# A change to a kernel

A Trainium2 kernel in raw Bass. Each change is traced through the code before it is run; then its result is given, and at the end why.

## The inputs

The reference program's inputs, by name, type and shape:

~~~text
x: float32 [16, 1024, 512]
ctx_1024: float32 [16, 64, 512]
fside_Bx16_0: float32 [16, 16]
L0_xattn_ln1_w: float32 [512]
L0_xattn_ln1_b: float32 [512]
L0_xattn_ln2_w: float32 [512]
L0_xattn_ln2_b: float32 [512]
L0_xattn_Wq: float32 [512, 1024]
L0_xattn_Wkv: float32 [512, 2048]
L0_xattn_Wout: float32 [1024, 512]
L0_ffn_weight: float32 [512, 512]
L0_ffn_aux_weight1: float32 [512, 512]
L0_ffn_aux_weight2: float32 [512, 512]
L0_ffn_bias: float32 [512]
~~~

## The kernel

This version passes the check below. Parts that the changes do not touch are left out, as marked.

~~~python
from contextlib import ExitStack
import numpy as np
import concourse.bass as bass
from concourse import mybir
F32 = mybir.dt.float32
F32R = mybir.dt.float32r
ALU = mybir.AluOpType
ACT = mybir.ActivationFunctionType
AX_XY = mybir.AxisListType.XY
P = 128
BANK = 512
EPS = 1e-5
B, ROWS, D = 16, 1024, 512
CTX, H, DH = 64, 16, 64
INNER = H * DH
PAIRS = H // 2
DC = D // P
TPB = ROWS // P
T = B * TPB
RING = 8
SCALE = DH ** -0.5
assert DH == CTX == P // 2 and D == BANK and INNER == 2 * BANK and TPB == 8 == RING
def build(nc, x, x_turned, ctx_rows, fs_cols, ln1_w, ln1_b, ln2_w, ln2_b, wqT, wkv, wout, ffn_wT, aux1T, aux2,
          ffn_bias, ident_in, out):
    p_scratch = nc.dram_tensor("p_scratch", (2, P, INNER), F32, kind="Internal").ap()
# ... lines 26 to 33 left out
    with ExitStack() as ctx:
        def sb(name, cols, dt=F32):
            return ctx.enter_context(nc.sbuf_tensor(name, [P, cols], dt))
        def sem(name):
            return ctx.enter_context(nc.semaphore(name))
# ... lines 39 to 41 left out
        N_hi, N_lo = sb("N_hi", PAIRS * D, F32R), sb("N_lo", PAIRS * D, F32R)
        Wo_hi, Wo_lo = sb("Wo_hi", PAIRS * D, F32R), sb("Wo_lo", PAIRS * D, F32R)
        W3_hi, W3_lo = sb("W3_hi", DC * D, F32R), sb("W3_lo", DC * D, F32R)
        bdv = sb("bdv", PAIRS * 2 * P, F32R)
        wst = [sb(f"wst{i}", 2 * P, F32R) for i in range(2)]
        evac = sb("evac", BANK)
        xT_hi, xT_lo = sb("xT_hi", D, F32R), sb("xT_lo", D, F32R)
        x2T_hi, x2T_lo = sb("x2T_hi", D, F32R), sb("x2T_lo", D, F32R)
# ... lines 50 to 54 left out
        k_raw, k_hi, k_lo = sb("k_raw", BANK), sb("k_hi", BANK, F32R), sb("k_lo", BANK, F32R)
        land = sb("land", BANK)
        p_moved, x2_moved, turned = sb("p_moved", INNER), sb("x2_moved", D), sb("turned", D)
# ... lines 58 to 79 left out
        bq, bn1, bn_w, mv1, mv_w = (take(n) for n in (PAIRS, 6, 6, 2, 8))
# ... lines 81 to 83 left out
        head_ones = bdv[:, 0:P]
        ku_hi, ku_lo = (x2T_hi, x2T_lo), (xT_hi, xT_lo)
        take = carve()
        xr = [take(D) for _ in range(4)]
        S = [take(INNER) for _ in range(2)]
        xT, hid = take(D), take(D)
        bias = take(INNER)
        xr = xr + [take(D) for _ in range(RING - 4)]
# ... lines 92 to 98 stand in the diff
            if not isinstance(n, int) or n > 0:
                eng.wait_ge(s, n)
        def passes(eng, ps, pairs, wait_lo=None, last=True):
            n = 0
            for sh, _, mh, ml in pairs:
                for mv in (mh, ml):
                    mm = eng.matmul(ps, sh, mv, start=(n == 0), stop=False)
                    n += 1
            if wait_lo:
                wait_lo()
            for k, (_, sl, mh, _) in enumerate(pairs):
                mm = eng.matmul(ps, sl, mh, start=False, stop=(k == len(pairs) - 1))
            return mm
        RING_W = 5
        m1_raw = [stage_more[:, i * BANK:(i + 1) * BANK] for i in range(4)] + xr[2:4] + [S[0][:, i * BANK:(i + 1) * BANK] for i in range(2)]
# ... lines 114 to 122 left out
        chunks += [(wk_v[1, k], Wo_hi, Wo_lo, k * 1024, None) for k in range(4)]
# ... lines 124 to 127 left out
        chunks += [(WO[g], Wo_hi, Wo_lo, g * 1024, "k") for g in range(4)]
        CHUNKS = len(chunks)
        turn_bank, prod_ps = banks[0:4], banks[4:8]
        CTX_TILES = B * CTX // P
        pe_steps = [("mix", 0), ("mix", 1), ("turn", 0), ("w3", 0), ("w3", 1), ("turn", 1),
                    ("w3", 2), ("turn", 2), ("w3", 3), ("turn", 3)]
        steps = [("split", 0), ("split", 1), ("stats", 0), ("norm", 0), ("split", 2), ("split", 3),
                 ("center", 4), ("center", 5), ("split", 4), ("a12", 0), ("a12", 1), ("split", 5),
                 ("a12", 2), ("a12", 3), ("turn", 0), ("load", 3), ("stats", 1), ("norm", 1), ("split", 6),
                 ("stats", 2), ("norm", 2), ("w3", 0), ("split", 7), ("w3", 1), ("turn", 1), ("load", 4),
                 ("stats", 3), ("norm", 3), ("split", 8), ("w3", 2), ("turn", 2), ("load", 5), ("split", 9),
                 ("w3", 3), ("turn", 3), ("load", 6), ("stats", 4), ("norm", 4)]
        beside = {0: [("split", 10), ("stats", 5), ("norm", 5)], 1: [("split", 11), ("load", 7), ("stats", 6), ("norm", 6)],
                  2: [("turn", 4), ("stats", 7), ("norm", 7)], 3: [("split", 12)], 4: [("turn", 5)],
                  5: [("turn", 6), ("split", 13)], 6: [("turn", 7)],
# ... lines 143 to 155 left out
        s_const, s_ones, s_ident, s_ln1, s_rows = (sem(n) for n in ("s_const", "s_ones", "s_ident", "s_ln1", "s_rows"))
        s_stage = [sem(f"s_stage{i}") for i in range(RING_W)]
        s_ctx = [sem(f"s_ctx{i}") for i in range(3)]
        CENTERED = {c: n for n, c in enumerate((4, 5, *range(WQ_FIRST, WQ_FIRST + 4)))}
        s_wbn, s_wag, s_wc = sem("s_wbn"), sem("s_wag"), sem("s_wc")
        s_bq, s_fold, s_fac = sem("s_bq"), sem("s_fold"), sem("s_fac")
        s_shi, s_slo = sem("s_shi"), sem("s_slo")
        s_cbn, s_cag, s_cv, s_crs, s_cz, s_czw, s_czb = (sem(n) for n in (
            "s_cbn", "s_cag", "s_cv", "s_crs", "s_cz", "s_czw", "s_czb"))
        s_a12, s_w3, s_turn = ([sem(f"{n}{w}") for w in ("", "_hi", "_lo")] for n in ("s_a12", "s_w3", "s_turn"))
        s_kv, s_kvo = sem("s_kv"), sem("s_kvo")
        s_ku, s_kuh, s_kul, s_kb, s_kbo = (sem(n) for n in ("s_ku", "s_kuh", "s_kul", "s_kb", "s_kbo"))
        s_kbst = [sem(f"s_kbst{i}") for i in range(2)]
        s_kvst = [sem(f"s_kvst{i}") for i in range(2)]
        def evacuated(step, i):
# ... lines 171 to 173 left out
            hi, lo, col = (M1_hi, M1_lo, 2048) if step == "a12" else (W3_hi, W3_lo, 0)
            return [y[:, col + i * D:col + (i + 1) * D] for y in (hi, lo)] + [prod_ps[i][:]]
        sems_of = {"a12": s_a12, "w3": s_w3, "turn": s_turn}
        ctx_t = ctx_rows.rearrange("(n p) d -> n p d", p=P)
        def setup_sp(sp):
            def load_chunk(c):
                at_least(sp, s_slo, c - RING_W + 1)
                dst, src = stage[c % RING_W], chunks[c][0]
                if len(src.shape) == 3:
                    dst = dst.rearrange("p (k n) -> p k n", k=2)
                sp.dma_start(dst, src).then_inc(s_stage[c % RING_W], 16)
            def load_row(row, dst, s):
                sp.dma_start(dst, row.rearrange("(a n) -> a n", a=1).to_broadcast([P, D])).then_inc(s, 16)
            def load_ctx(i):
                sp.dma_start(ctx_in[i % 3], ctx_t[i]).then_inc(s_ctx[i % 3], 16)
            def store_bias(k):
                half, p = k // 8, k % 8
# ... lines 191 to 205 left out
            for step, i in steps:
# ... lines 207 to 218 left out
                if step == "kv":
                    which, half, p = kv_where(i)
                    sp.wait_ge(s_kvo, i + 1)
# ... lines 222 to 261 left out
        def setup_pool(pool):
# ... lines 263 to 267 left out
            for step, i in steps:
# ... lines 269 to 280 left out
                if step == "center":
# ... lines 282 to 285 left out
                    pool.tensor_tensor(rows, rows, means, ALU.subtract).then_inc(s_wc, 1)
                if step == "kv" and i >= 16:
                    k = i - 16
                    pool.wait_ge(s_kuh, k + 1)
                    pool.tensor_tensor(ku_lo[k % 2][:], ku[k % 2], ku_hi[k % 2][:].bitcast(F32), ALU.subtract).then_inc(s_kul, 1)
            pow1(pool, 0)
        def bias_evacuate(act, k):
            act.wait_ge(s_kb, k + 1)
            at_least(act, s_kbst[k % 2], 32 * (k // 2))
            act.copy(bias_out[k % 2], kb_ps[k % 2][:]).then_inc(s_kbo, 1)
        def setup_act(act):
            for step, i in steps:
                if step == "split":
                    _, hi, _, col, gate = chunks[i]
# ... lines 300 to 307 left out
                    act.copy(hi[:, col:col + 1024], stage[i % RING_W]).then_inc(s_shi, 1)
                if step in sems_of:
                    made, to_hi, _ = sems_of[step]
                    hi, _, ps = evacuated(step, i)
                    act.wait_ge(made, i + 1)
                    act.copy(hi, ps).then_inc(to_hi, 1)
                if step == "kv" and i < 16:
                    act.wait_ge(s_kv, i + 1)
                    at_least(act, s_kvst[i % 2], 16 * (i // 2))
                    act.copy(kv_out[i % 2], prod_ps[i % 4][:]).then_inc(s_kvo, 1)
                if step == "kv" and i >= 16:
# ... lines 319 to 321 left out
                    act.copy(ku_hi[k % 2][:], ku[k % 2]).then_inc(s_kuh, 1)
                    if k >= 3:
                        bias_evacuate(act, k - 3)
                if step == "k0":
                    act.wait_ge(s_k0in, 16)
                    act.wait_ge(s_kz, 1)
                    act.copy(k0_diag(0, i), k0_dense(i)).then_inc(s_k0h, 1)
        def setup_dve(dve):
            dve.memset(bdv[:].bitcast(F32), 0.0).then_inc(s_ones, 1)
            dve.wait_ge(s_ones, 1)
            for half in range(2):
                own = slice(half * DH, (half + 1) * DH)
                dve.memset(bdv[own, own].bitcast(F32), 1.0).then_inc(s_ones, 1)
            for step, i in steps:
# ... lines 336 to 343 left out
                if step == "norm":
                    dve.wait_ge(s_crs, i + 1)
                    dve.tensor_scalar(ctx_in[i % 3], ctx_in[i % 3], mv1[:, 0:1], rs1[:, 0:1],
                                      ALU.subtract, ALU.mult).then_inc(s_cz, 1)
                if step == "split":
                    _, hi, lo, col, _ = chunks[i]
                    src = stage[i % RING_W]
                    dve.wait_ge(s_shi, i + 1)
                    dve.tensor_tensor(lo[:, col:col + 1024], src, hi[:, col:col + 1024].bitcast(F32),
                                      ALU.subtract).then_inc(s_slo, 1)
                if step in sems_of:
                    _, to_hi, to_lo = sems_of[step]
                    hi, lo, ps = evacuated(step, i)
                    dve.wait_ge(to_hi, i + 1)
                    dve.tensor_tensor(lo, ps, hi.bitcast(F32), ALU.subtract).then_inc(to_lo, 1)
                if step == "fold":
                    c = WQ_FIRST + i
                    src = stage[c % RING_W]
# ... lines 362 to 393 left out
                if step == "kv" and i >= 16:
                    k = i - 16
                    half, p = k // 8, k % 8
# ... lines 397 to 403 left out
                    dve.wait_ge(s_kvo, i)
# ... lines 405 to 407 left out
                    dve.tensor_tensor(by_batch(kv_out[i % 2]), by_batch(prod_ps[i % 4][:]), of_head(F_fac),
                                      ALU.mult).then_inc(s_kvo, 1)
                if step == "k0":
                    dve.wait_ge(s_k0h, i + 1)
                    dve.tensor_tensor(k0_diag(1, i), k0_dense(i), k0_diag(0, i).bitcast(F32), ALU.subtract).then_inc(s_k0l, 1)
# ... lines 413 to 418 left out
        def setup_pe(pe):
            for step, i in pe_steps:
                if step == "mix":
                    ks = (2 * i, 2 * i + 1)
                    st = lambda y, k: y[:, k * D + m * P:k * D + (m + 1) * P]
                    mo = lambda y, k: y[:, k * D:(k + 1) * D]
# ... lines 425 to 429 left out
                    for m in range(4):
                        for k in ks:
                            pe.matmul(prod_ps[m][:], st(M0_hi, k), mo(M1_lo, k), start=False, stop=False)
                            mm = pe.matmul(prod_ps[m][:], st(M0_lo, k), mo(M1_hi, k), start=False, stop=(k == 3))
                        if i == 1:
                            mm.then_inc(s_a12[0], 1)
                if step == "w3":
# ... lines 437 to 440 left out
                    mo = lambda y, k: y[:, 2048 + k * D:2048 + (k + 1) * D]
                    passes(pe, prod_ps[i][:], [(st(M0_hi, k), st(M0_lo, k), mo(M1_hi, k), mo(M1_lo, k))
                                               for k in range(DC)]).then_inc(s_w3[0], 1)
                if step == "turn":
                    if i == 0:
                        pe.wait_ge(s_ident, 16)
                    at_least(pe, s_turn[2], i - 3)
# ... lines 448 to 451 left out
                if step == "kv":
                    which, half, p = kv_where(i)
# ... lines 454 to 457 left out
                    if i in (0, 8):
                        pe.wait_ge(s_turn[2], 4 + 4 * half)
                    if i < 4:
                        pe.wait_ge(s_w3[2], i + 1)
                    else:
                        pe.wait_ge(s_kvo, i - 3)
                    w = (Wo_hi, Wo_lo) if which else (M0_hi, M0_lo)
                    st = lambda y, k: y[:, k * INNER + p * P:k * INNER + (p + 1) * P]
                    mo = lambda y, k: y[:, k * 1024 + half * BANK:k * 1024 + (half + 1) * BANK]
                    passes(pe, prod_ps[i % 4][:], [(st(w[0], k), st(w[1], k), mo(N_hi, k), mo(N_lo, k))
# ... lines 468 to 470 left out
        two = lambda name: [sem(f"{name}{i}") for i in range(2)]
        s_xin = [sem(f"s_xin{i}") for i in range(RING)]
        s_xout = [sem(f"s_xout{i}") for i in range(RING)]
        s_kin, s_vin = sem("s_kin"), sem("s_vin")
        s_xsum1, s_mean1, s_sq1, s_var1, s_rs1 = (sem(n) for n in ("s_xsum1", "s_mean1", "s_sq1", "s_var1", "s_rs1"))
        s_xsum2, s_mean2, s_sq2, s_var2, s_rs2 = (sem(n) for n in ("s_xsum2", "s_mean2", "s_sq2", "s_var2", "s_rs2"))
        s_x2w, s_x2r, s_x2t = sem("s_x2w"), sem("s_x2r"), sem("s_x2t")
        s_xT = sem("s_xT")
        s_xTh, s_xTl = sem("s_xTh"), sem("s_xTl")
# ... lines 480 to 486 stand in the diff
        s_m1r = two("s_m1r")
        s_m1w = sem("s_m1w")
        s_k0in, s_kz, s_k0h, s_k0l, s_wstw = (sem(n) for n in ("s_k0in", "s_kz", "s_k0h", "s_k0l", "s_wstw"))
        s_wst, s_tw_half = two("s_wst"), two("s_tw_half")
        s_mt, s_tev, s_tw = sem("s_mt"), sem("s_tev"), sem("s_tw")
        s_land, s_lh, s_ll = sem("s_land"), sem("s_lh"), sem("s_ll")
        s_n, s_nh, s_nl = sem("s_n"), sem("s_nh"), sem("s_nl")
        s_bin = sem("s_bin")
        s_kh, s_kl = sem("s_kh"), sem("s_kl")
        s_vh, s_vp = sem("s_vh"), sem("s_vp")
        J2 = CTX // 2
        heads = lambda a: a.rearrange("p (h s k j) -> p h k s j", h=2, s=2, j=J2)
        half_of = lambda a, q: a[:, q * BANK:(q + 1) * BANK]
        H2 = H // 2
        def diag(bd, part, half):
            blocks = bd[half * DH:(half + 1) * DH, :].rearrange("p (q c) -> p q c", c=2 * P)
            return blocks[:, :, part * P + half * CTX:part * P + (half + 1) * CTX]
        def bd_cols(bd, p, part, n=1):
            return bd[:, (2 * p + part) * P:(2 * p + part + n) * P]
        def dense(y, half):
            return y[half * DH:(half + 1) * DH, :].rearrange("p (q j) -> p q j", j=CTX)
        def load_x(sp, u, r):
            at_least(sp, s_xout[r], 16 * (u // RING))
            if u in (2, 3):
                sp.wait_ge(s_m1w, 16 * 8)
            sp.dma_start(xr[r], x_t[bass.ds(u, 1), :, :].rearrange("o p d -> (o p) d")).then_inc(s_xin[r], 16)
        def load_xT(sp, u):
            at_least(sp, s_xTl, u)
            sp.dma_start(xT, xT_t[bass.ds(u, 1), :, :].rearrange("o p c -> (o p) c")).then_inc(s_xT, 16)
        def load_bias(sp, b):
            at_least(sp, s_sb[1], 8 * b)
            if b < 2:
                for w in s_kbst:
                    sp.wait_ge(w, 32 * (4 if b == 0 else 8))
# ... lines 521 to 534 stand in the diff
            return blocks[:, :, half * CTX:(half + 1) * CTX]
        def k0_dense(half):
            return k0_raw[half * DH:(half + 1) * DH, :].rearrange("p (n j) -> p n j", j=CTX)
        def v_prepare_act(act, b):
            act.wait_ge(s_vin, 16 * b + 16)
            if b == 0:
# ... lines 541 to 547 stand in the diff
        def m_ps(c, b):
            return m0_ps[c % 4][:].rearrange("p (i b a j) -> p i b a j", i=2, b=2, j=J2)[:, :, b]
        def m1_part(c):
            return m1_raw[c // 2][:, (c % 2) * 2 * P:(c % 2 + 1) * 2 * P]
        def m_part(y, c, dt=F32R):
            dc, g = m_where(c)
            cols = half_of(y[:, dc * INNER:(dc + 1) * INNER].bitcast(dt), g // 2)
            return cols.rearrange("p (a k j) -> p k a j", a=4, j=J2)[:, 2 * (g % 2):2 * (g % 2) + 2]
# ... lines 556 to 558 left out
        def fold_m_pe(pe):
            pe.wait_ge(s_k0l, 2)
            for c in range(16):
                if c < 4:
                    pe.wait_ge(s_kvo, (29, 29, 29, 31)[c])
# ... lines 564 to 568 left out
                for i in range(2):
# ... lines 570 to 572 left out
                    ps = m0_ps[c % 4][:, i * 2 * P:(i + 1) * 2 * P]
                    pe.matmul(ps, st(M1_hi), k_of(0), start=True, stop=False)
                    pe.matmul(ps, st(M1_hi), k_of(1), start=False, stop=False)
                    mm = pe.matmul(ps, st(M1_lo), k_of(0), start=False, stop=True)
                mm.then_inc(s_m, 1)
        def m1_read(eng, c, copy):
            copy(m1_part(c).rearrange("p (i a j) -> p i a j", i=2, j=J2), m_ps(c, 1)).then_inc(s_m1r[c % 2], 1)
        def m0_act(act):
            for c in range(16):
                act.wait_ge(s_m, c + 1)
                act.copy(m_part(M0_hi, c), m_ps(c, 0)).then_inc(s_mh, 1)
                if c % 2 == 0:
                    m1_read(act, c, act.copy)
# ... lines 586 to 591 left out
                if c == 12:
                    act.wait_ge(s_const, 3)
                    ln1_stats(act, 0, 0)
        def m0_dve(dve):
            for c in range(16):
# ... lines 597 to 599 left out
                dve.tensor_tensor(m_part(M0_lo, c), m_ps(c, 0), m_part(M0_hi, c, F32), ALU.subtract).then_inc(s_ml, 1)
# ... lines 601 to 613 left out
        def first_of_pair(t):
            return [tile_at[t, place] // 4 for place in "AC" if tile_at.get((t, place), 1) % 4 == 0]
# ... lines 616 to 619 left out
        def load_k(sp, kp):
            if kp < TILES // 4:
                b0, nb = GROUPS[kp // 8]
                at_least(sp, s_kl, kp)
                for half in range(2):
                    sp.dma_start(k_raw[half * DH:(half + 1) * DH, 0:2 * nb * CTX].rearrange("e (h c) -> e h c", h=2),
                                 kv_scratch[0, kp % 8, :, b0:b0 + nb, :].rearrange("(h e) b j -> e h (b j)", h=2)).then_inc(s_kin, 16)
        def k_split_hi(act, kp):
            cols = slice(0, 2 * GROUPS[kp // 8][1] * CTX)
            act.wait_ge(s_kin, 32 * kp + 32)
            at_least(act, s_mt, 4 * kp)
            act.copy(k_hi[:, cols], k_raw[:, cols]).then_inc(s_kh, 1)
        def k_split_lo(eng, kp):
            cols = slice(0, 2 * GROUPS[kp // 8][1] * CTX)
            eng.wait_ge(s_kh, kp + 1)
            eng.tensor_tensor(k_lo[:, cols], k_raw[:, cols], k_hi[:, cols].bitcast(F32), ALU.subtract).then_inc(s_kl, 1)
# ... lines 636 to 639 left out
        def tile_pe(pe, n):
            nb, ps, _ = tile_bufs(n)
            pe.wait_ge(s_wst[n % 2], 16 * (n // 2) + 16)
            pe.wait_ge(s_kl, n // 4 + 1)
            at_least(pe, s_tev, n)
            for h in range(2):
                own = slice(h * nb * CTX, (h + 1) * nb * CTX)
                st = wst[n % 2][:, h * P:(h + 1) * P]
                pe.matmul(ps[:, own], st, k_hi[:, own], start=True, stop=False)
                mm = pe.matmul(ps[:, own], st, k_lo[:, own], start=False, stop=True)
            mm.then_inc(s_mt, 1)
        def tile_evacuate(act, n):
            nb, ps, buf = tile_bufs(n)
            act.wait_ge(s_mt, n + 1)
            if n == 0:
                act.wait_ge(s_kvo, 4 * PAIRS)
            if nb == 2:
                at_least(act, s_tw_half[n % 2], 16 * (n // 2))
            elif n == 32:
# ... lines 659 to 662 left out
            act.copy(buf.rearrange("p (b h j) -> p h b j", b=nb, h=2), ps.rearrange("p (h b j) -> p h b j", h=2, b=nb)).then_inc(s_tev, 1)
# ... lines 664 to 669 left out
        def landed_in(t):
            if t < TPB:
                return t - 1 if t else None
            return t if t < T - TPB else None
        def load_land(sp, l):
            b, j = l // 8, l % 8
            at_least(sp, s_ll, l)
            if b and j == 1:
# ... lines 678 to 684 stand in the diff
                if b + 1 == 2:
                    for q in s_tw_half:
                        sp.wait_ge(q, 16 * stored // 2)
                if b + 1 in (4, 8, 12):
                    sp.wait_ge(s_tw, 16 * (32 * ((b + 1) // 4 - 1) + stored))
            sp.dma_start(land[:], m_scratch[b + 1, j % 4, j // 4]).then_inc(s_land, 16)
        def m_land(y, l):
            b, j = l // 8, l % 8
            return half_of(y[(b + 1) % 2][:, (j % 4) * INNER:(j % 4 + 1) * INNER], j // 4).rearrange("p (a k j) -> p a k j", a=4, k=4)
        land_raw = land[:].rearrange("p (k a j) -> p a k j", a=4, k=4)
        def land_hi(act, l):
            b = l // 8
            act.wait_ge(s_land, 16 * l + 16)
            at_least(act, s_sc[1], 8 * b)
            if l == 0:
                act.wait_ge(s_m, 16)
                act.wait_ge(s_wstw, 16 * 16)
            act.copy(m_land(M_hi, l), land_raw).then_inc(s_lh, 1)
# ... lines 703 to 727 stand in the diff
            act.activation(st[:, 1:2], st[:, 0:1], ACT.Identity, scale=-1.0 / D).then_inc(s_mean, 1)
            act.wait_ge(s_mean, u + 1)
            act.activation(junk_ps[:], src, ACT.Square, bias=st[:, 1:2], accum_out=st[:, 2:3]).then_inc(s_sq, 1)
            act.wait_ge(s_sq, u + 1)
            at_least(act, s_rs, u)
            act.activation(var[:], st[:, 2:3], ACT.Identity, bias=eps[:], scale=mul / D).then_inc(s_var, 1)
        def ln1_stats(act, u, r):
            x_loaded(act, u, r)
            layernorm_stats(act, xr[r], st1, var1, eps1, s_xsum1, s_mean1, s_sq1, s_var1, s_rs1, u, 1.0 + EPS)
        def pow1(pool, u):
            pool.wait_ge(s_var1, u + 1)
            at_least(pool, s_sb[1], u)
            pool.tensor_tensor(rs1[:], var1[:], minus_half[:], ALU.pow).then_inc(s_rs1, 1)
        def xT_split_hi(act, u):
            act.wait_ge(s_xT, 16 * u + 16)
            if u == 0:
                act.wait_ge(s_kb, 2 * PAIRS)
            at_least(act, s_sc[1], u)
            act.copy(xT_hi[:], xT).then_inc(s_xTh, 1)
        def xT_split_lo(eng, u):
            eng.wait_ge(s_xTh, u + 1)
            at_least(eng, s_sc[1], u)
            eng.tensor_tensor(xT_lo[:], xT, xT_hi[:].bitcast(F32), ALU.subtract).then_inc(s_xTl, 1)
        def tile_of(u):
            return 0 <= u < T
        def slot_sp(sp, t, m):
# ... lines 754 to 794 stand in the diff
            if m == 0 and 0 < t < T:
                load_v(sp, t // TPB)
            elif 0 < t < TPB:
                load_land(sp, t)
            elif TPB <= t < T - TPB - 1:
                load_land(sp, t + 1)
            if m == TPB - 1 and t + 1 < T:
                load_bias(sp, (t + 1) // TPB)
# ... lines 803 to 821 stand in the diff
                load_land(sp, 0)
            elif m == 0 and t + 1 < T - TPB:
                load_land(sp, t + 1)
        def slot_pe(pe, t, m):
            M_hi_now, M_lo_now = M_hi[t // TPB % 2], M_lo[t // TPB % 2]
# ... lines 827 to 833 left out
            if t < T:
                pe.wait_ge(s_xTh, t + 1)
                for q in range(2):
                    if t == 0:
                        pe.wait_ge(s_ml, 8 * q + 8)
# ... lines 839 to 853 stand in the diff
            for q in range(2):
                if tile_of(t - 2):
                    if m == 2:
                        pe.wait_ge(s_nl, u + 4 + 4 * q)
                    ks = range(4 * q, 4 * q + 4)
                    pe.wait_ge(s_pTh[q], u + 1)
                    for k in ks:
                        for mv in (N_hi, N_lo):
                            pe.matmul(O_ps[:], st(pT_hi, k), n_cols(mv, k), start=(k == 0 and mv is N_hi), stop=False)
                    pe.wait_ge(s_pTl[q], u + 1)
                    for k in ks:
                        mm = pe.matmul(O_ps[:], st(pT_lo, k), n_cols(N_hi, k), start=False, stop=(k == 7))
# ... lines 866 to 880 stand in the diff
                if (u, place) in tile_at:
                    tile_evacuate(act, tile_at[u, place])
            def exp(q):
                act.wait_ge(s_sub[q], t + 1)
                s = half_of(S[t % 2], q)
                act.activation(s, s, ACT.Exp).then_inc(s_ex[q], 1)
            def pT_hi_part(q, u):
# ... lines 888 to 905 stand in the diff
                exp(0)
# ... lines 907 to 932 stand in the diff
            def read_scores(q):
                dve.wait_ge(s_sc[q], t + 1)
                if m == 0 and q == 0:
                    dve.wait_ge(s_bin, 2 * t + 16)
                if t == 0 and q == 0:
                    dve.wait_ge(s_m1w, 16 * 8)
                dve.wait_ge(s_rs1, t + 1)
                dve.scalar_tensor_tensor(out=half_of(S[t % 2], q), in0=S_ps[q][:], scalar=rs1[:, 0:1],
                                         in1=half_of(bias, q), op0=ALU.mult, op1=ALU.add).then_inc(s_sb[q], 1)
            def maximum(q):
                dve.wait_ge(s_sb[q], t + 1)
                dve.tensor_reduce(row_max[t % 2][:, q * H2:(q + 1) * H2], heads(half_of(S[t % 2], q)), AX_XY,
                                  ALU.max).then_inc(s_mx[q], 1)
            def inverse_sums(q):
                hs = slice(q * H2, (q + 1) * H2)
                dve.wait_ge(s_ex[q], t + 1)
                dve.tensor_reduce(row_sum[t % 2][:, hs], heads(half_of(S[t % 2], q)), AX_XY, ALU.add).then_inc(s_sum[q], 1)
                dve.wait_ge(s_sum[q], t + 1)
# ... lines 951 to 971 stand in the diff
                dve.scalar_tensor_tensor(out=hid, in0=F_ps[:], scalar=rs2[:, 0:1], in1=ffn_bias_row[:],
# ... lines 973 to 1015 stand in the diff
                for h in range(2):
                    s = half_of(S[t % 2], q)[:, h * 256:(h + 1) * 256].rearrange("p (s k j) -> p s k j", s=2, j=J2)
                    row = row_max[t % 2][:, q * H2 + 4 * h:q * H2 + 4 * h + 4].unsqueeze(1).unsqueeze(3)
                    last = pool.tensor_tensor(s, s, row.to_broadcast([P, 2, 4, J2]), ALU.subtract)
                last.then_inc(s_sub[q], 1)
            def normalise(q):
                pool.wait_ge(s_inv[q], t + 1)
# ... lines 1023 to 1032 stand in the diff
                subtract_maximum(0)
            if landed_in(t) is not None:
                land_lo(pool, landed_in(t))
            if t < T:
                subtract_maximum(1)
            if t == 0:
# ... lines 1039 to 1058 stand in the diff
            def _(sp):
                setup_sp(sp)
                run(sp, slot_sp)
                for r in range(RING):
                    sp.wait_ge(s_xout[r], 16 * (T // RING))
            @block.tensor
# ... lines 1065 to 1084 left out
def kernel(x, ctx_1024, fside_Bx16_0, L0_xattn_ln1_w, L0_xattn_ln1_b, L0_xattn_ln2_w, L0_xattn_ln2_b,
# ... lines 1086 to 1089 left out
    fs_cols = np.ascontiguousarray(
        np.repeat(np.asarray(fside_Bx16_0).reshape(B, PAIRS, 2).transpose(2, 0, 1).reshape(2, 1, B * PAIRS), P // 2, axis=1)
        .reshape(P, B * PAIRS))
    arrays = {
        "x": np.ascontiguousarray(x),
        "x_turned": np.ascontiguousarray(np.asarray(x).reshape(T, P, DC, P).transpose(0, 3, 2, 1).reshape(T, P, D)),
        "ctx_rows": np.ascontiguousarray(np.asarray(ctx_1024).reshape(B * CTX, D)),
# ... lines 1097 to 1099 left out
        "wqT": np.ascontiguousarray(np.asarray(L0_xattn_Wq).T),
        "wkv": np.ascontiguousarray(L0_xattn_Wkv), "wout": np.ascontiguousarray(L0_xattn_Wout),
        "ffn_wT": np.ascontiguousarray(np.asarray(L0_ffn_weight).T.reshape(D, 4, DC, P // 4).transpose(0, 2, 1, 3).reshape(D, D)),
        "aux1T": np.ascontiguousarray(np.asarray(L0_ffn_aux_weight1).T),
# ... lines 1104 to 1114 left out
~~~

## The check

Each version is built for the chip and then run in the instruction-level simulator with its race detector on. The run must end, and the outputs must be finite and agree with the reference within bounds. A version can fail by a data race, a semaphore race, a deadlock, NaN or inf, wrong values, a read of memory that it has not written, or a refusal by the build. The simulator fills memory that was never written with NaN and refuses most reads of bytes that still belong to an earlier tile. The race detector takes semaphore waits and drains, with what follows from them, as order. Queue order serves between TensorE's matmuls and transposes, except in the row-tile case below; on another engine it does not order a compute instruction's write after an earlier compute instruction's read, whatever the distance. It also counts as data races, when nothing orders them, two engines on one PSUM bank and 32-partition quadrant, reads included; two matmuls from different row tiles of one tiling mode into one bank and quadrant; and two Pool instructions in which different Q7 cores both read or both write the same 16 partitions, the cores being counted from each operand's start partition. A wait on an engine's compute instruction covers its earlier compute instructions. Most reads of SBUF or PSUM bytes last written under another tensor's name are refused, padding included.

## Change 1, to the kernel above

~~~diff
--- before.py
+++ after.py
@@ -92,7 +92,7 @@
         banks = [ctx.enter_context(nc.psum_tensor(f"bank{i}", [P, BANK], F32)) for i in range(8)]
         S_ps = banks[0:2]
         tile_ps, junk_ps, O_ps, F_ps = banks[4:8]
-        fold_ps = banks[0:4]
+        first_fold_ps, fold_ps = [banks[i] for i in (2, 3, 7)], banks[0:4]
         kb_ps = banks[0:2]
         m0_ps = [banks[i] for i in (2, 3, 4, 6)]
         def at_least(eng, s, n):
@@ -480,7 +480,7 @@
         s_x2Th, s_x2Tl = sem("s_x2Th"), sem("s_x2Tl")
         s_sc, s_sb, s_mx, s_sub, s_ex = two("s_sc"), two("s_sb"), two("s_mx"), two("s_sub"), two("s_ex")
         s_sum, s_inv, s_p = two("s_sum"), two("s_inv"), two("s_p")
-        s_pw, s_pr = two("s_pw"), two("s_pr")
+        s_pw, s_pr = two("s_pw"), sem("s_pr")
         s_pt, s_pTh, s_pTl = two("s_pt"), two("s_pTh"), two("s_pTl")
         s_o, s_x2, s_f, s_fb, s_th, s_y = (sem(n) for n in ("s_o", "s_x2", "s_f", "s_fb", "s_th", "s_y"))
         s_m, s_mh, s_ml = (sem(n) for n in ("s_m", "s_mh", "s_ml"))
@@ -521,14 +521,16 @@
             sp.dma_start(bias, bias_scratch[bass.ds(b, 1), :].to_broadcast([P, INNER])).then_inc(s_bin, 16)
         def x_loaded(eng, u, r):
             eng.wait_ge(s_xin[r], 2 * (u - r) + 16)
+        def v_raw(b):
+            return land if b else x2_moved
         def load_v(sp, b):
             at_least(sp, s_ll, min(8 * b + 1, T - TPB) if b else 0)
             src = kv_scratch[1].rearrange("q p b j -> b p q j")[bass.ds(b, 1)].rearrange("o p q j -> (o p) q j")
-            sp.dma_start(land[:].rearrange("p (q j) -> p q j", j=CTX), src).then_inc(s_vin, 16)
+            sp.dma_start(v_raw(b)[:].rearrange("p (q j) -> p q j", j=CTX), src).then_inc(s_vin, 16)
         def diag_lo(dve, bd, s_hi, s_done, b):
             dve.wait_ge(s_hi, b + 1)
             for half in range(2):
-                last = dve.tensor_tensor(diag(bd, 1, half), dense(land, half), diag(bd, 0, half).bitcast(F32), ALU.subtract)
+                last = dve.tensor_tensor(diag(bd, 1, half), dense(v_raw(b), half), diag(bd, 0, half).bitcast(F32), ALU.subtract)
             last.then_inc(s_done, 1)
         def k0_diag(part, half):
             blocks = bdk[half * DH:(half + 1) * DH, part * 2048:(part + 1) * 2048].rearrange("p (n c) -> p n c", c=P)
@@ -541,7 +543,7 @@
                 act.wait_ge(s_kb, 2 * PAIRS)
             at_least(act, s_n, 8 * b)
             for half in range(2):
-                last = act.copy(diag(bdv, 0, half), dense(land, half))
+                last = act.copy(diag(bdv, 0, half), dense(v_raw(b), half))
             last.then_inc(s_vh, 1)
         m_where = lambda c: ((c // 2) % 4, 2 * (c // 8) + c % 2)
         in_pairs = lambda a: a.rearrange("p (i a j) -> p i a j", i=2, j=J2)
@@ -678,7 +680,6 @@
                 sp.wait_ge(s_vp, b + 1)
             if j == 0:
                 if b == 0:
-                    sp.wait_ge(s_vp, 1)
                     sp.wait_ge(s_m1w, 16 * 8)
             if j % 4 == 0:
                 stored = 16 * (j // 4 + 1)
@@ -703,25 +704,29 @@
         def land_lo(eng, l):
             eng.wait_ge(s_lh, l + 1)
             eng.tensor_tensor(m_land(M_lo, l), land_raw, m_land(M_hi, l).bitcast(F32), ALU.subtract).then_inc(s_ll, 1)
-        def fold_n_pe(pe, b8, ps, free):
+        def fold_banks(b8):
+            return fold_ps if b8 else first_fold_ps
+        def fold_n_pe(pe, b8, free):
             pe.wait_ge(s_vp, b8 // 8 + 1)
-            for p in ps:
-                if p < 4:
+            use = fold_banks(b8)
+            for p in range(PAIRS):
+                if p < len(use):
                     free(p)
                 else:
-                    pe.wait_ge(s_nl, b8 + p - 3)
+                    pe.wait_ge(s_nl, b8 + p - len(use) + 1)
                 mo = lambda y: y[:, p * D:(p + 1) * D]
-                passes(pe, fold_ps[p % 4][:], [(bd_cols(bdv, p, 0), bd_cols(bdv, p, 1), mo(Wo_hi), mo(Wo_lo))]).then_inc(s_n, 1)
-        def fold_hi(act, b8, cs, produced, done, dst):
+                passes(pe, use[p % len(use)][:], [(bd_cols(bdv, p, 0), bd_cols(bdv, p, 1), mo(Wo_hi), mo(Wo_lo))]).then_inc(s_n, 1)
+        def fold_n_act(act, b8, cs):
+            use = fold_banks(b8)
             for c in cs:
-                act.wait_ge(produced, b8 + c + 1)
-                act.copy(dst(c), fold_ps[c % 4][:]).then_inc(done, 1)
-        def fold_lo(dve, b8, cs, produced, done, hi, lo):
+                act.wait_ge(s_n, b8 + c + 1)
+                act.copy(n_cols(N_hi, c), use[c % len(use)][:]).then_inc(s_nh, 1)
+        def fold_n_dve(dve, b8, cs):
+            use = fold_banks(b8)
             for c in cs:
-                dve.wait_ge(produced, b8 + c + 1)
-                dve.tensor_tensor(lo(c), fold_ps[c % 4][:], hi(c).bitcast(F32), ALU.subtract).then_inc(done, 1)
+                dve.wait_ge(s_nh, b8 + c + 1)
+                dve.tensor_tensor(n_cols(N_lo, c), use[c % len(use)][:], n_cols(N_hi, c).bitcast(F32), ALU.subtract).then_inc(s_nl, 1)
         n_cols = lambda y, c: y[:, c * D:(c + 1) * D]
-        N_fold = (s_nh, s_nl, lambda c: n_cols(N_hi, c), lambda c: n_cols(N_lo, c))
         def layernorm_stats(act, src, st, var, eps, s_sum, s_mean, s_sq, s_var, s_rs, u, mul):
             act.activation(junk_ps[:], src, ACT.Identity, accum_out=st[:, 0:1]).then_inc(s_sum, 1)
             act.wait_ge(s_sum, u + 1)
@@ -754,41 +759,43 @@
             def store(place, u=t):
                 if (u, place) in tile_at:
                     tile_store(sp, tile_at[u, place])
-            def read_p(q, u):
-                sp.wait_ge(s_pw[q], 16 * u + 16)
-                at_least(sp, s_pt[q], u)
-                for a in range(4):
-                    src = p_scratch[u % 2].rearrange("(g r) (q a c) -> q a r g c", g=4, q=2, a=4)[q, a]
-                    dst = half_of(p_moved, q)[a * J2:(a + 1) * J2, :].rearrange("p (g c) -> p g c", g=4)
-                    sp.dma_start(dst, src).then_inc(s_pr[q], 16)
-            def write_p(q):
-                sp.wait_ge(s_p[q], t + 1)
-                sp.dma_start(p_scratch[t % 2][:, q * BANK:(q + 1) * BANK], half_of(S[t % 2], q)).then_inc(s_pw[q], 16)
             def next_wst(place, u=t):
                 if (u, place) in tile_at:
                     load_wst(sp, tile_at[u, place] + 2)
+            def write_p(q):
+                sp.wait_ge(s_p[q], t + 1)
+                sp.dma_start(p_scratch[t % 2].rearrange("p (a q c) -> q p a c", a=4, q=2)[q],
+                             half_of(S[t % 2], q).rearrange("p (a c) -> p a c", a=4)).then_inc(s_pw[q], 16)
+            if 0 < t < T - 1:
+                load_xT(sp, t + 1)
+            next_wst("D", t - 1)
+            if t + 2 < T:
+                load_x(sp, t + 2, (t + 2) % RING)
+            if tile_of(t - 1):
+                u = t - 1
+                for q in range(2):
+                    sp.wait_ge(s_pw[q], 16 * u + 16)
+                at_least(sp, s_pt[1], u)
+                for a in range(4):
+                    src = p_scratch[u % 2].rearrange("(g r) (a w) -> a r g w", g=4, a=4)[a]
+                    sp.dma_start(p_moved[a * J2:(a + 1) * J2, :].rearrange("p (g w) -> p g w", g=4), src).then_inc(s_pr, 16)
+            if t == TPB:
+                load_land(sp, t)
+            store("D", t - 1)
             if tile_of(t - 3):
                 u = t - 3
                 sp.wait_ge(s_x2w, 16 * u + 16)
                 at_least(sp, s_x2t, u)
+                if u == 0:
+                    sp.wait_ge(s_vp, 1)
                 for a in range(4):
                     src = x2_scratch[u % 2].rearrange("(g r) (a c) -> a r g c", g=4, a=4)[a]
                     dst = x2_moved[a * J2:(a + 1) * J2, :].rearrange("p (g c) -> p g c", g=4)
                     sp.dma_start(dst, src).then_inc(s_x2r, 16)
-            next_wst("D", t - 1)
-            if tile_of(t - 1):
-                read_p(1, t - 1)
-            if 0 < t < T - 1:
-                load_xT(sp, t + 1)
-            if t == TPB:
-                load_land(sp, t)
-            store("D", t - 1)
-            if tile_of(t - 4):
-                u, r = t - 4, (t - 4) % RING
+            if tile_of(t - 5):
+                u, r = t - 5, (t - 5) % RING
                 sp.wait_ge(s_y, u + 1)
                 sp.dma_start(out_t[bass.ds(u, 1), :, :].rearrange("o p d -> (o p) d"), xr[r]).then_inc(s_xout[r], 16)
-            if t + 2 < T:
-                load_x(sp, t + 2, (t + 2) % RING)
             next_wst("A")
             for kp in first_of_pair(t):
                 load_k(sp, kp + 1)
@@ -803,19 +810,14 @@
             store("A")
             if t < T:
                 write_p(0)
-            if t != 1:
-                next_wst("B")
-                store("B")
+            next_wst("B")
+            store("B")
+            if t < T:
+                write_p(1)
             if tile_of(t - 2):
                 u = t - 2
                 sp.wait_ge(s_x2, u + 1)
                 sp.dma_start(x2_scratch[u % 2], xr[u % RING]).then_inc(s_x2w, 16)
-            if t < T:
-                write_p(1)
-                read_p(0, t)
-            if t == 1:
-                next_wst("B")
-                store("B")
             next_wst("C")
             store("C")
             if t == 0:
@@ -839,15 +841,15 @@
                         pe.wait_ge(s_kbo, 15 + q)
                     elif m == 0:
                         pe.wait_ge(s_ll, t - 4 + 4 * q)
-                    elif m == 2:
+                    elif m == 2 and t > 2:
                         pe.wait_ge(s_nl, t + 3 + q)
                     at_least(pe, s_sb[q], t)
                     mo = lambda y, k: y[:, k * INNER + q * BANK:k * INNER + (q + 1) * BANK]
                     passes(pe, S_ps[q][:], [(st(xT_hi, k), st(xT_lo, k), mo(M_hi_now, k), mo(M_lo_now, k)) for k in range(DC)],
                            (lambda: pe.wait_ge(s_xTl, t + 1)) if q == 0 else None).then_inc(s_sc[q], 1)
             tile("A")
-            if t == 1:
-                fold_n_pe(pe, 0, range(8), lambda c: pe.wait_ge(s_sb[c], t + 1) if c < 2 else None)
+            if t == 2:
+                fold_n_pe(pe, 0, lambda p: pe.wait_ge(s_kvo, 4 * PAIRS))
             if tile_of(t - 2):
                 u = t - 2
                 at_least(pe, s_x2, u)
@@ -866,15 +868,15 @@
                     if q == 1:
                         mm.then_inc(s_o, 1)
                 tile("BC"[q])
-            if tile_of(t - 3):
-                u = t - 3
+            if tile_of(t - 4):
+                u = t - 4
                 pe.wait_ge(s_x2Th, u + 1)
                 at_least(pe, s_fb, u)
                 mo = lambda y, k: y[:, k * D:(k + 1) * D]
                 passes(pe, F_ps[:], [(st(x2T_hi, k), st(x2T_lo, k), mo(W3_hi, k), mo(W3_lo, k)) for k in range(DC)],
-                       lambda: pe.wait_ge(s_x2Tl, t - 2)).then_inc(s_f, 1)
+                       lambda: pe.wait_ge(s_x2Tl, u + 1)).then_inc(s_f, 1)
             if m == 1 and 1 < t < T:
-                fold_n_pe(pe, t - 1, range(8), lambda c: pe.wait_ge(s_sb[c], t + 1) if c < 2 else None)
+                fold_n_pe(pe, t - 1, lambda p: pe.wait_ge(s_sb[p], t + 1) if p < 2 else None)
             tile("D")
         def slot_act(act, t, m):
             def evacuate(place, u=t):
@@ -888,18 +890,22 @@
                 at_least(act, s_o, u)
                 act.wait_ge(s_pt[q], u + 1)
                 act.copy(half_of(pT_hi, q), turned[:]).then_inc(s_pTh[q], 1)
-            for kp in first_of_pair(t):
-                k_split_hi(act, kp)
+            if t > 1:
+                for kp in first_of_pair(t):
+                    k_split_hi(act, kp)
             if tile_of(t - 2):
                 pT_hi_part(1, t - 2)
-            if tile_of(t - 4):
-                act.wait_ge(s_fb, t - 3)
+            if tile_of(t - 5):
+                act.wait_ge(s_fb, t - 4)
                 act.activation(hid, hid, ACT.Tanh).then_inc(s_th, 1)
             evacuate("D", t - 1)
-            if tile_of(t - 3):
-                u = t - 3
+            if tile_of(t - 4):
+                u = t - 4
                 act.wait_ge(s_x2, u + 1)
                 layernorm_stats(act, xr[u % RING], st2, var2, eps2, s_xsum2, s_mean2, s_sq2, s_var2, s_rs2, u, 1.0)
+                act.wait_ge(s_x2t, u + 1)
+                at_least(act, s_f, u)
+                act.copy(x2T_hi[:], turned[:]).then_inc(s_x2Th, 1)
             if landed_in(t) is not None:
                 land_hi(act, landed_in(t))
             if t < T:
@@ -907,26 +913,28 @@
             evacuate("A")
             if t == 0:
                 xT_split_hi(act, 1)
-            if t + 1 < T:
+            if t == 2:
+                fold_n_act(act, 0, range(4))
+            elif t + 1 < T:
                 ln1_stats(act, t + 1, (t + 1) % RING)
             if t < T:
                 exp(1)
-            if t == 1:
-                fold_hi(act, 0, range(8), s_n, s_nh, N_fold[2])
+            if t == 0:
+                k_split_hi(act, 0)
+            if t == 2:
+                fold_n_act(act, 0, range(4, 8))
             evacuate("B")
             if 0 < t < T - 1:
                 xT_split_hi(act, t + 1)
-            if tile_of(t - 3):
-                act.wait_ge(s_x2t, t - 2)
-                at_least(act, s_f, t - 3)
-                act.copy(x2T_hi[:], turned[:]).then_inc(s_x2Th, 1)
+            if t == 2:
+                ln1_stats(act, t + 1, (t + 1) % RING)
             evacuate("C")
             if tile_of(t - 1):
                 pT_hi_part(0, t - 1)
             if m == 0 and t < T:
                 v_prepare_act(act, t // TPB)
             if m == 1 and 1 < t < T:
-                fold_hi(act, t - 1, range(8), s_n, s_nh, N_fold[2])
+                fold_n_act(act, t - 1, range(8))
             if t == TPB - 1:
                 land_hi(act, t)
         def slot_dve(dve, t, m):
@@ -951,21 +959,21 @@
                 sums = row_sum[t % 2][:, hs].rearrange("p (h k) -> p h k", h=2).unsqueeze(2).to_broadcast([P, 2, 2, 4])
                 dve.reciprocal(row_inv[t % 2][:, q * H:(q + 1) * H].rearrange("p (h s k) -> p h s k", h=2, s=2),
                                sums).then_inc(s_inv[q], 1)
-            def turn(landed, done):
-                blocks = landed.rearrange("p (g k j) -> p k g j", g=4, j=J2)
+            def turn(blocks, done):
                 dve.transpose(turned[:].rearrange("p (k g r) -> p k g r", k=4, g=4), blocks).then_inc(done, 1)
+            def turn_p(q, u):
+                dve.wait_ge(s_pr, 64 * u + 64)
+                turn(p_moved[:].rearrange("p (g q k j) -> p q k g j", g=4, q=2, k=4)[:, q], s_pt[q])
             def pT_lo_part(q, u):
                 at_least(dve, s_o, u)
                 dve.wait_ge(s_pTh[q], u + 1)
                 dve.tensor_tensor(half_of(pT_lo, q), turned[:], half_of(pT_hi, q).bitcast(F32),
                                   ALU.subtract).then_inc(s_pTl[q], 1)
             if tile_of(t - 2):
-                u = t - 2
-                dve.wait_ge(s_pr[1], 64 * u + 64)
-                dve.wait_ge(s_pTl[0], u + 1)
-                turn(half_of(p_moved, 1), s_pt[1])
-            if tile_of(t - 4):
-                u = t - 4
+                dve.wait_ge(s_pTl[0], t - 1)
+                turn_p(1, t - 2)
+            if tile_of(t - 5):
+                u = t - 5
                 dve.wait_ge(s_f, u + 1)
                 at_least(dve, s_y, u)
                 dve.wait_ge(s_rs2, u + 1)
@@ -973,43 +981,47 @@
                                          op0=ALU.mult, op1=ALU.add).then_inc(s_fb, 1)
             if tile_of(t - 2):
                 pT_lo_part(1, t - 2)
+            if tile_of(t - 4):
+                u = t - 4
+                dve.wait_ge(s_x2r, 64 * u + 64)
+                dve.wait_ge(s_pTl[1], min(t - 1, T))
+                turn(x2_moved[:].rearrange("p (g k j) -> p k g j", g=4, j=J2), s_x2t)
             if t < T:
                 read_scores(0)
                 maximum(0)
-                read_scores(1)
-                maximum(1)
-            if tile_of(t - 3):
-                u = t - 3
-                dve.wait_ge(s_x2r, 64 * u + 64)
-                dve.wait_ge(s_pTl[1], min(t - 1, T))
-                turn(x2_moved[:], s_x2t)
-            if t < T:
-                inverse_sums(0)
-                inverse_sums(1)
-            if t == 1:
-                fold_lo(dve, 0, range(8), *N_fold)
-            if tile_of(t - 3):
-                u = t - 3
+            if tile_of(t - 4):
+                u = t - 4
                 dve.wait_ge(s_x2Th, u + 1)
                 at_least(dve, s_f, u)
                 dve.tensor_tensor(x2T_lo[:], turned[:], x2T_hi[:].bitcast(F32), ALU.subtract).then_inc(s_x2Tl, 1)
+            if t < T:
+                read_scores(1)
+                maximum(1)
+            if t == 1:
+                diag_lo(dve, bdv, s_vh, s_vp, 0)
+            if t < T:
+                inverse_sums(0)
+            if t == 2:
+                fold_n_dve(dve, 0, range(4))
+            if t < T:
+                inverse_sums(1)
+            if t == 2:
+                fold_n_dve(dve, 0, range(4, 8))
             if tile_of(t - 2):
                 u = t - 2
                 dve.wait_ge(s_o, u + 1)
                 dve.tensor_tensor(xr[u % RING], O_ps[:], xr[u % RING], ALU.add).then_inc(s_x2, 1)
             if tile_of(t - 1):
-                u = t - 1
-                dve.wait_ge(s_pr[0], 64 * u + 64)
-                if t >= 3:
-                    dve.wait_ge(s_x2Tl, t - 2)
-                elif t == 2:
-                    dve.wait_ge(s_pTl[1], 1)
-                turn(half_of(p_moved, 0), s_pt[0])
-                pT_lo_part(0, u)
-            if m == 0 and t < T:
+                if t >= 4:
+                    dve.wait_ge(s_x2Tl, t - 3)
+                elif t >= 2:
+                    dve.wait_ge(s_pTl[1], t - 1)
+                turn_p(0, t - 1)
+                pT_lo_part(0, t - 1)
+            if m == 0 and 0 < t < T:
                 diag_lo(dve, bdv, s_vh, s_vp, t // TPB)
             if m == 1 and 1 < t < T:
-                fold_lo(dve, t - 1, range(8), *N_fold)
+                fold_n_dve(dve, t - 1, range(8))
         def slot_pool(pool, t, m):
             def subtract_maximum(q):
                 pool.wait_ge(s_mx[q], t + 1)
@@ -1023,10 +1035,11 @@
                 s = half_of(S[t % 2], q).rearrange("p (c j) -> p c j", j=J2)
                 inv = row_inv[t % 2][:, q * H:(q + 1) * H].unsqueeze(2).to_broadcast([P, H, J2])
                 pool.tensor_tensor(s, s, inv, ALU.mult).then_inc(s_p[q], 1)
-            for kp in first_of_pair(t):
-                k_split_lo(pool, kp)
-            if tile_of(t - 4):
-                u = t - 4
+            if t > 1:
+                for kp in first_of_pair(t):
+                    k_split_lo(pool, kp)
+            if tile_of(t - 5):
+                u = t - 5
                 pool.wait_ge(s_th, u + 1)
                 pool.tensor_tensor(xr[u % RING], xr[u % RING], hid, ALU.add).then_inc(s_y, 1)
             if t < T:
@@ -1039,20 +1052,22 @@
                 xT_split_lo(pool, 1)
             if t < T:
                 normalise(0)
+                if t == 0:
+                    k_split_lo(pool, 0)
                 normalise(1)
             if 0 < t < T - 1:
                 xT_split_lo(pool, t + 1)
             if t + 1 < T:
                 pow1(pool, t + 1)
-            if tile_of(t - 3):
-                u = t - 3
+            if tile_of(t - 4):
+                u = t - 4
                 pool.wait_ge(s_var2, u + 1)
                 at_least(pool, s_fb, u)
                 pool.tensor_tensor(rs2[:], var2[:], minus_half[:], ALU.pow).then_inc(s_rs2, 1)
             if t == TPB - 1:
                 land_lo(pool, t)
         def run(eng, slot):
-            for t in range(T + 4):
+            for t in range(T + 5):
                 slot(eng, t, t % TPB)
         with nc.Block() as block:
             @block.sync
~~~

### Trace

1. Hunks in order.
- PSUM: `first_fold_ps` = banks 2, 3, 7; later folds keep banks 0-3.
- `s_pr` becomes one semaphore.
- `v_raw(0)` = `x2_moved`, later batches `land`; `load_v`, `diag_lo` and the V copy follow it. `load_land(0)` loses its `s_vp` wait.
- The N fold helpers are rewritten with `use[p % len(use)]`.
- SP: the P read merges both halves, order changes, the x2 read gains `s_vp` at u == 0, and the output store moves to t-5.
- PE: the first fold moves to t == 2; the FFN matmul moves to t-4.
- ACT/DVE/Pool: FFN work slips one slot, K split 0 moves into slot 0, first folds are interleaved at t == 2, and `diag_lo(0)` moves to slot 1. `run` gets T + 5 slots.

2. P layout. The write view is `"p (a q c) -> q p a c"`, so the column is a*256 + q*128 + c. The read with w = 256 puts it at g*256 + q*128 + c on partitions a*32+r. The turn splits `(g q k j)` as 4*2*4*32 = 1024 and selects q, leaving [128, k, g, 32], the same block order as the removed form. Values match.

3. Can the merged `s_pr` be met by wrong increments? Each tile adds 4*16 = 64. The reads of u wait `at_least(sp, s_pt[1], u)`, i.e. `turn_p(1, u-1)`, which itself waited for 64*u. Both P turns of u-1 precede that increment on DVE. So no two groups are in flight together, and `p_moved` is free.

4. Is `p_scratch[t % 2]` overwritten during an older read? In slot 2 SP first waits `s_pt[1] >= 1`, so tile 0's reads have landed before `write_p` of tile 2. Slot t gives the same for t-2. `S[t % 2]`: the DVE in slot t waits 64*(t-2)+64 on `s_pr`, whose DMAs were issued after both `s_pw` waits for t-2. The score write is ordered after the store's read.

5. `x2_scratch`: slot 4 writes u=2 into half 0. Earlier in slot 4 SP waits `s_x2t >= 1`, and that turn waited for `s_x2r` of u=0. For `x2_moved`, the read of u=0 in slot 3 waits `s_vp >= 1`, covering both V readers, since `diag_lo` waits `s_vh`. Later reads wait for the previous turn.

6. `turned`, slot t. `turn_p(1,t-2)` waits `s_pTl[0] >= t-1`; the x2 turn waits `s_pTl[1]`; `turn_p(0,t-1)` waits `s_x2Tl >= t-3` from t = 4, and `s_pTl[1] >= t-1` at 2 and 3. The ACT readers precede the lo readers through `s_pTh`, `s_x2Th`.
Is the tail open? In slot T+3 the x2 turn waits only `s_pTl[1] >= T`, while `x2T_lo` of slot T+2 read `turned` on the same DVE; queue order would not serve. But earlier in slot T+3 the DVE runs `dve.wait_ge(s_f, u + 1)` with u = T-2, and that PE pass waited for `s_x2Tl`. Slot T+2 closes the same way.

7. First fold banks. p = 0,1,2 wait `s_kvo >= 32`, all prod evacuations, so bank 7 is free. p = 3..7 wait `s_nl` 1..5, the reader of p-3 each time. Banks 2 and 3 last held M pieces c = 12, 13; slot 0's score pass waits `s_ml >= 16`. The DVE half of the m1 reads is left out. F first uses bank 7 at t = 4, after the slot 2 wait `s_nl >= 8`. Skipping `s_nl` before the scores at t = 2 is right: nothing has folded, and banks 0 and 1 are not used.
The batch 1 fold (t = 9) uses four banks; slot 10 scores wait `s_nl` 13 and 14, the readers of p = 4 and 5. Right.

8. Deadlock at t = 2? PE issues both scores, tile A, then the fold. p = 3 needs `s_nl` 1. ACT reaches `fold_n_act(range(4))` after exp(0); DVE reaches c = 0 after `inverse_sums(0)`, which needs exp(0). p = 7 needs `s_nl` 5, hence `inverse_sums(1)`, hence exp(1), which ACT runs after c = 0..3. Those need `s_n` 4, which needs only `s_nl` 1. Pool's second subtraction needs `maximum(1)`, before the folds. ACT c = 4..7 needs `s_n` 8, reached with `s_nl` 5. SP's wait for tile B comes after, and the fold needs no DMA of slot 2. No cycle.

9. Slot 0: Pool's `k_split_lo(0)` sits before `normalise(1)`. Could `load_k(0)` be issued after `write_p(1)`? The slot's SP lines are printed and contain only `load_k(sp, kp + 1)`, so load 0 comes from setup. The `t > 1` guard is right only if `first_of_pair` names nothing but pair 0 in slots 0 and 1, and slot 0 has no A tile. `tile_at` is left out. Tiles beginning at (1, "A") would fit.

10. FFN. Slot t: stats of t-4, `x2T_hi` after `s_f >= t-4` (F of t-5, slot t-1), `x2T_lo` after `s_x2Th`, PE after `s_fb >= t-4`, made early in the DVE slot. `rs2` waits the same `s_fb`. `hid` waits `s_y`. Every dependency points to an earlier slot or an earlier place.

11. Ring: `load_x(t+2)` reuses tile t-6's slot, stored in slot t-1, and waits `s_xout`. Slots run to T+4, which stores T-1. At t = 0 `load_x(2)` has only blocks inactive at t = 0 moved around it. `load_xT(t+1)` waits for splits through tile t, done in slot t-1.

12. `load_v(0)` has no wait on `x2_moved`. Whether setup keeps something there (`kv_out`, `bias_out`, `k0_raw`) is left out. `land` after losing the `s_vp` wait: no V data is in it for batch 0. For b >= 1, `load_land` keeps the `s_vp` wait at j == 1. `diag_lo(0)` finishes in slot 1, before the fold's `s_vp >= 1`; the `bdv` lo blocks are not read earlier.

13. Forecast. No fault follows from the printed lines. The riskiest new access is V landing in `x2_moved`; its later reuse is closed by `sp.wait_ge(s_vp, 1)`, while its setup side is unseen. Next comes the pair schedule behind the `t > 1` guard. A pass is the likelier result; failing that, a data race.

Verdict before the run: it passes the check (chance of passing: 74 in 100).

### Result

The version passed the check. It also gave the right result on a Trainium2 chip.

## Why change 1 passed

A near version deadlocked:

~~~text
DeadlockException: Deadlock detected!
simulate(): machine quiescent with 16 timeline(s) still parked — deadlock:
  Core 0: ACT waits for PE, PE waits for DVE, DVE waits for ACT.
  Core 0: ACT is stuck at I-16251 (EventSemaphore, just before kernel.py:665): s_mt (Sem230) is 5 and must be >= 6. PE I-5360 (Matmult, kernel.py:651) would add 1, but comes 20 instructions after I-5336, where PE is stuck; 122 more instructions would add to it.
  Core 0: PE is stuck at I-5336 (Matmult, kernel.py:105): s_nl (Sem238) is 4 and must be >= 5. DVE I-22393 (TensorTensor, kernel.py:728) would add 1, but DVE is s
~~~

From that version to this one:

~~~diff
--- before.py
+++ after.py
@@ -920,9 +920,9 @@
             if t < T:
                 exp(1)
-            evacuate("B")
             if t == 0:
                 k_split_hi(act, 0)
             if t == 2:
                 fold_n_act(act, 0, range(4, 8))
+            evacuate("B")
             if 0 < t < T - 1:
                 xT_split_hi(act, t + 1)
~~~

The place that could most easily have closed a cycle is slot 2 on ACT: `fold_n_act(act, 0, range(4, 8))` must come before `evacuate("B")`. The first fold has only three banks. PE's p = 7 therefore waits for `s_nl` to reach 0 + 7 - 3 + 1 = 5. That is the DVE subtraction of c = 4, which waits for `s_nh` 5, ACT's copy of c = 4. PE issues tile B only after the whole fold, at `tile("BC"[q])`.

The near version put `evacuate("B")` ahead of these copies. ACT then waits for `s_mt >= 6`, which PE adds 20 instructions after I-5336. PE stands at I-5336 with `s_nl` 4, needing 5. DVE I-22393 would add it, and DVE waits for ACT, as the message says. With the two lines in the new order, ACT copies c = 4 once `s_n` is 5, which needs only `s_nl` 2. The fold then drains and tile B follows.

The deciding rule comes from the code and the message: each engine runs its own stream in program order, so ACT's evacuation of a tile must not precede a copy that PE needs before it issues that tile. The chip run passed separately.

The trace in hindsight. The forecast was right. Step 8 decided it: it found p = 7's need of `s_nl` 5 and the order of the ACT copies, and no cycle. It placed SP's wait for tile B after the fold, but never tested ACT's own `evacuate("B")`, the position on which the near version failed. Step 13 named V landing in `x2_moved` as the riskiest access instead. Steps 7, 9 and 12 left something to unprinted lines: the DVE half of the `m1_read` work, `tile_at` behind the `t > 1` guard, and the setup contents of `x2_moved`. The simulator pass settles these doubts for the check. `s_mt` standing at 5 before tile B of slot 2 likely fits tiles 0 to 3 in slot 1 and tile 4 at "A".

To carry over. When a fold is given fewer PSUM banks and interleaved with other work, list for each engine the waits before and after it in program order, and check that no evacuation of a later matmul stands ahead of a copy the producer still needs.
